# A change to a kernel

A Trainium2 kernel in Tile for eight cores. Each change is traced through the code before it is run; then its result is given, and at the end why.

## The inputs

From the reference program:

~~~python
kernel_name = 'mk_metaformer_d1_conv_nchw1024_r2_adc235'
~~~

The reference program's inputs, by name, type and shape, before any split over the cores:

~~~text
x: bfloat16 [4, 512, 24, 24]
L0_conv_global_token: bfloat16 [1, 1, 128]
L0_conv_in_proj_w: bfloat16 [512, 128]
L0_conv_conv_w: bfloat16 [256, 4]
L0_conv_conv_b: bfloat16 [256]
L0_conv_x_proj_w: bfloat16 [40, 256]
L0_conv_dt_proj_w: bfloat16 [256, 8]
L0_conv_dt_proj_b: bfloat16 [256]
L0_conv_A_log: bfloat16 [256, 16]
L0_conv_D: bfloat16 [256]
L0_conv_out_proj_w: bfloat16 [128, 256]
L0_ffn_memory_tokens: bfloat16 [256, 128, 512]
L0_ffn_memory_router: bfloat16 [512, 256]
~~~

## The kernel

This version passes the check below.

~~~python
import numpy as np
import concourse.bass as bass
from concourse import mybir
DT = mybir.dt
ACT = mybir.ActivationFunctionType
OP = mybir.AluOpType
F32, BF, F16, U32, I32 = DT.float32, DT.bfloat16, DT.float16, DT.uint32, DT.int32
UNITS = [384, 480, 480, 480, 480]
CHUNKS = [(0, 0, 384), (1, 0, 480), (2, 0, 480), (3, 0, 480), (4, 0, 288), (4, 288, 192)]
NST = 16
HW = 576
LOOK = 10
DVE_HC = set(range(92, 96))
LAG = 5
def input_shard_spec():
    batch = ("core_a", "core_b")
    return {
        "x": (batch, None, None, None),
        "L0_conv_dt_proj_w": ("hbm", None),
        "L0_conv_dt_proj_b": ("hbm",),
        "L0_conv_A_log": ("hbm", None),
        "L0_conv_D": ("hbm",),
        "L0_conv_out_proj_w": (None, "hbm"),
    }
def kernel(tc, ins, outs):
    nc = tc.nc
    x = ins["x"]
    out = outs[0]
    NU, NCH = len(UNITS), len(CHUNKS)
    ut0 = [sum(UNITS[:i]) for i in range(NU)]
    uhw0 = [t // 4 for t in ut0]
    unhw = [t // 4 for t in UNITS]
    cL = [c[2] for c in CHUNKS]
    nhw = [c // 4 for c in cL]
    hw0 = [sum(nhw[:i]) for i in range(NCH)]
    n8 = [n // 8 for n in nhw]
    groups = [list(range(8))]
    from contextlib import ExitStack
    es = ExitStack()
    with es:
        def sb(name, bufs=1):
            return es.enter_context(tc.tile_pool(name=name, bufs=bufs))
        cst = sb("cst")
        wk2 = sb("wk2", 2)
        wk3 = sb("wk3", 3)
        wk4 = sb("wk4", 4)
        wdA = sb("wdA", LOOK + 2)
        whc = sb("whc", LAG + 3)
        ps = es.enter_context(tc.tile_pool(name="ps", bufs=1, space=bass.MemoryType.PSUM))
        psd = es.enter_context(tc.tile_pool(name="psd", bufs=3, space=bass.MemoryType.PSUM))
        def misc(shape, name):
            return ps.tile(shape, F32, name=name, tag="misc", bufs=4)
        def py_tile(shape):
            return ps.tile(shape, F32, name="py", tag="py", bufs=1)
        rcv0 = cst.tile([128, 8, 4], F32, name="rcv0")
        snd1 = [cst.tile([128, 8, 4 * n8[i]], BF, name=f"snd1_{i}") for i in range(NCH)]
        rcv1 = [cst.tile([128, 8, 4 * n8[i]], BF, name=f"rcv1_{i}") for i in range(NCH)]
        res = [cst.tile([128, 16, nhw[i]], BF, name=f"res_{i}") for i in range(NCH)]
        snd2 = [cst.tile([128, 16, n8[i]], BF, name=f"snd2_{i}") for i in range(NCH)]
        rcv3 = cst.tile([128, 8, 256], BF, name="rcv3")
        cdram = [nc.dram_tensor(f"c_scr{i}", [NST, UNITS[i]], BF) for i in range(NU)]
        shared = [rcv0[:], rcv3[:]] + [t[:] for t in rcv1] + [t[:] for t in res]
        cc = es.enter_context(tc.collective(replica_groups=groups, shared_outs=shared, sems=2 + 2 * NCH))
        s_e0, s_e3 = cc.sems[0], cc.sems[1]
        s_e1 = cc.sems[2:2 + NCH]
        s_e2 = cc.sems[2 + NCH:2 + 2 * NCH]
        es.enter_context(tc.manual_schedule())
        xv = x[0].rearrange("(c r) h w -> c r (h w)", r=4)
        xt = cst.tile([128, 4, HW], BF, name="xt")
        alog = cst.tile([128, NST], BF, name="alog")
        nc.scalar.dma_start(out=alog[:], in_=ins["L0_conv_A_log"][:, :])
        nc.sync.dma_start(out=xt[:, :, 0:unhw[0]], in_=xv[:, :, 0:unhw[0]])
        w_all = cst.tile([128, 4, 128], BF, name="w_all")
        nc.sync.dma_start(out=w_all[:], in_=ins["L0_conv_in_proj_w"][:, :].rearrange("(b e) d -> e b d", b=4))
        cw_all = cst.tile([128, 2, 4], BF, name="cw_all")
        nc.scalar.dma_start(out=cw_all[:], in_=ins["L0_conv_conv_w"][:, :].rearrange("(b e) k -> e b k", b=2))
        cb_all = cst.tile([128, 2, 1], BF, name="cb_all")
        nc.scalar.dma_start(out=cb_all[:], in_=ins["L0_conv_conv_b"][:].rearrange("(b e o) -> e b o", b=2, o=1))
        tok = cst.tile([128, 1], BF, name="tok")
        nc.scalar.dma_start(out=tok[:], in_=ins["L0_conv_global_token"][0].rearrange("o d -> d o"))
        xw_all = cst.tile([40, 2, 128], BF, name="xw_all")
        nc.sync.dma_start(out=xw_all[:], in_=ins["L0_conv_x_proj_w"][:, :].rearrange("j (b e) -> j b e", b=2))
        dtw = cst.tile([128, 8], BF, name="dtw")
        nc.scalar.dma_start(out=dtw[:], in_=ins["L0_conv_dt_proj_w"][:, :])
        dtb = cst.tile([128, 1], BF, name="dtb")
        nc.scalar.dma_start(out=dtb[:], in_=ins["L0_conv_dt_proj_b"][:].unsqueeze(1))
        nc.sync.dma_start(out=xt[:, :, unhw[0]:HW], in_=xv[:, :, unhw[0]:HW])
        dD = cst.tile([128, 1], BF, name="dD")
        nc.sync.dma_start(out=dD[:], in_=ins["L0_conv_D"][:].unsqueeze(1))
        wo = cst.tile([128, 128], BF, name="wo")
        nc.sync.dma_start(out=wo[:], in_=ins["L0_conv_out_proj_w"][:, :])
        mk = np.ones((8, 128, 2), np.float32)
        for s in range(8):
            for ci in range(2):
                for j in range(n8[ci]):
                    if 1 <= hw0[ci] + s * n8[ci] + j <= 128:
                        mk[s, [b * n8[ci] + j for b in range(4)], ci] = 0.0
        rtr = cst.tile([128, 4, 256], BF, name="rtr")
        nc.sync.dma_start(out=rtr[:], in_=ins["L0_ffn_memory_router"][:, :].rearrange("(c r) m -> c r m", r=4))
        pid = nc.sync.partition_id()
        r64 = nc.sync.snap((pid % 2) * 64)
        lnmask = cst.tile([128, 2], F32, name="lnmask")
        nc.sync.dma_start(out=lnmask[:], in_=nc.inline_tensor(mk, "k_mk")[bass.ds(pid, 1)].rearrange("o k c -> (o k) c"))
        ident = cst.tile([128, 128], BF, name="ident")
        nc.gpsimd.memset(ident[:], 1.0)
        nc.gpsimd.affine_select(
            out=ident[:], in_=ident[:], pattern=[[-1, 128]], compare_op=OP.is_equal, fill=0.0, base=0, channel_multiplier=1
        )
        cM1 = cst.tile([128, 128], F16, name="cM1")
        nc.vector.memset(cM1[:], -1.0 / 512)
        cM1w = cst.tile([128, 512], F16, name="cM1w")
        nc.vector.memset(cM1w[:], 0.0)
        ones512 = cst.tile([128, 1], BF, name="ones512")
        nc.vector.memset(ones512[:], 1.0 / 512)
        vpid = nc.vector.partition_id()
        vhalf = nc.vector.snap(vpid % 2)
        vother = nc.vector.snap((vpid + 1) % 2)
        vbatch = nc.vector.snap(vpid // 2)
        xn = cst.tile([128, 4 + 2304], F16, name="xn")
        nc.vector.memset(xn[:, 0:3], 0.0)
        hst = cst.tile([128, NST, 480], BF, name="hst")
        uT = [cst.tile([128, 2, 514], F16, name=f"u{k}") for k in range(3)]
        dtuT = [cst.tile([128, 514], BF, name=f"dtu{k}") for k in range(2)]
        pads = [cst.tile([128, 4, 4, 128], BF, name=f"pad{k}") for k in range(2)]
        nc.gpsimd.memset(pads[0][:], 0.0)
        for t_ in uT:
            nc.gpsimd.memset(t_[:, :, 480:514], 0.0)
        for t_ in dtuT:
            nc.gpsimd.memset(t_[:, 480:514], 0.0)
        cM0 = cst.tile([128, 128], F16, name="cM0")
        nc.vector.tensor_scalar(out=cM0[:], in0=ident[:], scalar1=-1.0 / 512, scalar2=None, op0=OP.add)
        id16 = cst.tile([128, 128], F32, name="id16")
        nc.vector.tensor_scalar(out=id16[:], in0=ident[:], scalar1=1.0 / 16, scalar2=None, op0=OP.mult)
        halfid = cst.tile([128, 128], BF, name="halfid")
        nc.vector.tensor_scalar(out=halfid[:], in0=ident[:], scalar1=0.5, scalar2=None, op0=OP.mult)
        mask64 = cst.tile([128, 64], BF, name="mask64")
        nc.vector.tensor_tensor(mask64[:], ident[:, 0:64], ident[:, 64:128], op=OP.add)
        m32 = cst.tile([128, 32], BF, name="m32")
        nc.vector.tensor_tensor(m32[:], mask64[:, 0:32], mask64[:, 32:64], op=OP.add)
        mask32 = cst.tile([128, 32, 16], BF, name="mask32")
        nc.vector.tensor_copy(mask32[:], m32[:].unsqueeze(2).to_broadcast([128, 32, 16]))
        nc.gpsimd.memset(pads[1][:], 0.0)
        onesf = cst.tile([128, 128], F32, name="onesf")
        nc.gpsimd.memset(onesf[:], 1.0 / 512)
        one1 = cst.tile([1, 64], F32, name="one1")
        nc.gpsimd.memset(one1[:], 1.0)
        warm = cst.tile([128, 1], F32, name="warm")
        nc.scalar.activation(warm[:], ones512[:], ACT.Exp)
        ex0 = cst.tile([128, NST], F32, name="ex0")
        nc.scalar.activation(ex0[:], alog[:], ACT.Exp)
        nc.scalar.activation(warm[:], ones512[:], ACT.Silu)
        def spin(k):
            pw = misc([128, 512], "spin")
            for _ in range(k):
                nc.tensor.matmul(pw[:], cM1[:], cM1w[:], start=True, stop=True)
        st = {}
        def rsqrt16(v, eps, n, nm):
            a = wk3.tile([n, 1], F32, name=f"a_{nm}")
            y = wk3.tile([n, 3], F32, name=f"y_{nm}")
            b = wk3.tile([n, 2], F32, name=f"b_{nm}")
            nc.vector.tensor_scalar(out=a[:], in0=v, scalar1=eps, scalar2=None, op0=OP.add)
            yield 1
            nc.vector.tensor_scalar(
                out=y[:, 0:1].bitcast(I32), in0=a[:].bitcast(I32), scalar1=-0.5, scalar2=float(0x5F3759DF), op0=OP.mult, op1=OP.add
            )
            for k, c in ((0, 3.0), (1, 12.0)):
                yield 1
                nc.vector.scalar_tensor_tensor(out=b[:, k:k + 1], in0=y[:, k:k + 1], scalar=a[:], in1=y[:, k:k + 1], op0=OP.mult, op1=OP.mult)
                yield 1
                nc.vector.scalar_tensor_tensor(out=y[:, k + 1:k + 2], in0=b[:, k:k + 1], scalar=c, in1=y[:, k:k + 1], op0=OP.subtract, op1=OP.mult)
            return y[:, 2:3]
        def ln_in(j):
            n, h0_ = unhw[j], uhw0[j]
            pc = misc([128, 4, n], "pc")
            for r in range(4):
                for q in range(4):
                    nc.tensor.matmul(pc[:, r, :], (cM0 if q == r else cM1)[:], xt[:, q, h0_:h0_ + n], start=(q == 0), stop=(q == 3))
            sq = wk2.tile([128, 4, n], BF, name="sq")
            nc.scalar.activation(sq[:], pc[:], ACT.Square)
            yield 1
            pv = misc([128, 1 + n], "pv")
            for r in range(4):
                nc.tensor.matmul(pv[0:n, 0:1], sq[:, r, :], ones512[:], start=(r == 0), stop=(r == 3))
            yield 1
            y = yield from rsqrt16(pv[0:n, 0:1], 1e-6, n, "in")
            nc.tensor.matmul(pv[:, 1:1 + n], y.to_broadcast([n, 128]), id16[0:n, 0:n], start=True, stop=True)
            rsb = wk2.tile([128, n], F32, name="rsb")
            nc.scalar.activation(rsb[:], pv[:, 1:1 + n], ACT.Copy)
            yield 2
            xo = xn[:, 4 + ut0[j]:4 + ut0[j] + UNITS[j]].rearrange("p (h q w s) -> p q s h w", q=2, w=24, s=2)
            pcv = pc[:].rearrange("p (q s) (h w) -> p q s h w", q=2, w=24)
            rsv = rsb[:].rearrange("p (h w) -> p h w", w=24)
            for q in range(2):
                for s in range(2):
                    nc.vector.tensor_tensor(xo[:, q, s], pcv[:, q, s], rsv, op=OP.mult)
        def run_in(j):
            L = UNITS[j]
            o = 1 if j == 0 else 0
            lo = 0 if j == 0 else ut0[j] + 1
            Lc = L + o
            u = uT[j % 3]
            for b in range(2):
                pu = misc([128, Lc], "pu")
                for k in range(4):
                    nc.tensor.matmul(pu[:], wk[:, b, k, :], xn[:, lo + k:lo + k + Lc], start=(k == 0), stop=(k == 3))
                nc.scalar.activation(u[:, b, 0:Lc], pu[:], ACT.Silu, bias=cbf[:, b:b + 1])
            st[j] = dict(u=u, o=o, Lc=Lc)
        def z_of(j):
            L = UNITS[j]
            pz = misc([128, L], "pz")
            nc.tensor.matmul(pz[:], wzT[:], xn[:, 4 + ut0[j]:4 + ut0[j] + L], start=True, stop=True)
            g = wk4.tile([128, L], BF, name="g")
            nc.scalar.activation(g[:], pz[:], ACT.Silu)
            st[j]["g"] = g
        def dt_of(j):
            u, Lc = st[j]["u"], st[j]["Lc"]
            pd = misc([128, Lc], "pd")
            for b in range(2):
                nc.tensor.matmul(pd[:], wdt[:, b, :], u[:, b, 0:Lc], start=(b == 0), stop=(b == 1))
            dtt = wk4.tile([128, Lc], F32, name="dtt")
            nc.scalar.activation(dtt[:], pd[:], ACT.Softplus, bias=dtbf[:])
            st[j]["dt"] = dtt
        def c_of(j, eng):
            L, u, o = UNITS[j], st[j]["u"], st[j]["o"]
            pC = misc([16, L], "pC")
            for b in range(2):
                nc.tensor.matmul(pC[:], xwT[:, b, 24:40], u[:, b, o:o + L], start=(b == 0), stop=(b == 1))
            cs_ = wk2.tile([16, L], BF, name="c_sb")
            if eng is nc.vector:
                eng.tensor_copy(cs_[:], pC[:])
            else:
                eng.activation(cs_[:], pC[:], ACT.Copy)
            nc.sync.dma_start(out=cdram[j][:, :], in_=cs_[:])
            crep = wk2.tile([128, NST, L], BF, name="crep")
            for k in range(4):
                nc.sync.dma_start(
                    out=crep[:, 4 * k:4 * k + 4, :].rearrange("p n t -> p (n t)"),
                    in_=cdram[j][4 * k:4 * k + 4, :].rearrange("n t -> (n t)").unsqueeze(0).to_broadcast([128, 4 * L]),
                )
            st[j]["crep"] = crep
        def b_of(j, eng):
            L, u, o = UNITS[j], st[j]["u"], st[j]["o"]
            nb = (L + 127) // 128
            pB = misc([128, nb, 16], "pB")
            for k in range(nb):
                cs = slice(o + 128 * k, o + 128 * k + 128)
                for b in range(2):
                    nc.tensor.matmul(pB[:, k, :], u[:, b, cs], xwT[:, b, 8:24], start=(b == 0), stop=(b == 1))
            bT = wk2.tile([128, nb, 16], BF, name="bT")
            if eng is nc.vector:
                eng.tensor_copy(bT[:], pB[:])
            else:
                eng.activation(bT[:], pB[:], ACT.Copy)
            yield 2
            Bd = wk2.tile([128, nb, 32, 16], BF, name="Bd")
            for k in range(nb):
                nc.vector.tensor_tensor(Bd[:, k], mask32[:], bT[:, k:k + 1, :].to_broadcast([128, 32, 16]), op=OP.mult)
                yield 0
            st[j]["Bd"] = Bd
        def dtu_of(j, eng):
            L, u, o, Lc, dtt = UNITS[j], st[j]["u"], st[j]["o"], st[j]["Lc"], st[j]["dt"]
            nb = (L + 127) // 128
            dtu = dtuT[j % 2]
            eng.tensor_tensor(dtu[:, 0:Lc], dtt[:], u[:, 0, 0:Lc], op=OP.mult)
            yield 2
            pad = pads[j % 2]
            halves = (nc.scalar,) if eng is nc.gpsimd else (nc.vector, nc.scalar)
            pTs = []
            for e_ in halves:
                pT = misc([128, nb, 128], "pT")
                for k in range(nb):
                    nc.tensor.matmul(pT[:, k, :], dtu[:, o + 128 * k:o + 128 * k + 128], ident[:], start=True, stop=True)
                pTs.append(pT)
            for a in range(4):
                rows = slice(32 * a, 32 * a + 32)
                e_, pT = halves[a % len(halves)], pTs[a % len(halves)]
                if e_ is nc.scalar:
                    nc.scalar.activation(pad[rows, 0:nb, a, :], pT[rows], ACT.Copy)
                else:
                    e_.tensor_copy(pad[rows, 0:nb, a, :], pT[rows])
            st[j]["pad"] = pad
        def first_state():
            u, dtu = st[0]["u"], dtuT[0]
            pg = misc([128, 16], "pg")
            for b in range(2):
                nc.tensor.matmul(pg[:], u[:, b, 0:1].to_broadcast([128, 128]), xwT[:, b, 8:24], start=(b == 0), stop=(b == 1))
            dg = cst.tile([128, 1], F32, name="dg")
            nc.vector.tensor_copy(dg[:], dtu[:, 0:1])
            h0 = cst.tile([128, 16], F32, name="h0")
            nc.vector.tensor_scalar(out=h0[:], in0=pg[:], scalar1=dg[:], scalar2=None, op0=OP.mult)
            st["h"] = [h0[:, n:n + 1] for n in range(NST)]
        dAs, pbs, hcs = {}, {}, {}
        def decay(g):
            i, n = divmod(g, NST)
            j, off, L = CHUNKS[i]
            o = st[j]["o"] + off
            dA = wdA.tile([128, L], F32, name="dA")
            nc.scalar.activation(dA[:], st[j]["dt"][:, o:o + L], ACT.Exp, scale=Aneg[:, n:n + 1])
            dAs[g] = dA
        def inject(g):
            i, n = divmod(g, NST)
            j, off, L = CHUNKS[i]
            pb = psd.tile([128, L], F32, name="pb")
            pad, Bd = st[j]["pad"], st[j]["Bd"]
            for q in range(L // 32):
                k, a = divmod(q + off // 32, 4)
                nc.tensor.matmul(pb[:, 32 * q:32 * q + 32], pad[:, k, a, :], Bd[:, k, :, n], start=True, stop=True)
            pbs[g] = pb
        def scan(g):
            i, n = divmod(g, NST)
            j, off, L = CHUNKS[i]
            h = hst[:, n, 0:L]
            nc.vector.tensor_tensor_scan(h, dAs.pop(g)[:], pbs.pop(g)[:], st["h"][n], op0=OP.mult, op1=OP.add)
            st["h"][n] = hst[:, n, L - 1:L]
            hc = whc.tile([128, L], BF, name="hc")
            eng = nc.vector if g in DVE_HC else nc.gpsimd
            eng.tensor_tensor(hc[:], h, st[j]["crep"][:, n, off:off + L], op=OP.mult)
            hcs[g] = hc
        def readout(g):
            i, n = divmod(g, NST)
            j, off, L = CHUNKS[i]
            if n == 0:
                st["py", i] = py_tile([128, L])
                o = st[j]["o"] + off
                nc.tensor.matmul(st["py", i][:], diagD[:], st[j]["u"][:, 0, o:o + L], start=True, stop=False)
            nc.tensor.matmul(st["py", i][:], ident[:], hcs.pop(g)[:], start=False, stop=(n == NST - 1))
        def finish_chunk(i):
            j, off, L = CHUNKS[i]
            n = nhw[i]
            yg = wk2.tile([128, L], BF, name="yg")
            nc.vector.tensor_tensor(yg[:], st["py", i][:], st[j]["g"][:, off:off + L], op=OP.mult)
            yield 1
            po = misc([128, 4, n], "po")
            ygv = yg[:].rearrange("p (h q w s) -> p q s h w", q=2, w=24, s=2)
            for r in range(4):
                nc.tensor.matmul(po[:, r, :], woT[:], ygv[:, r // 2, r % 2], start=True, stop=False)
                nc.tensor.matmul(po[:, r, :], halfid[:], xt[:, r, hw0[i]:hw0[i] + n], start=False, stop=True)
            pov = po[:].rearrange("p r (s j) -> p s r j", s=8)
            nc.scalar.activation(snd1[i][:].rearrange("p s (r j) -> p s r j", r=4), pov, ACT.Copy)
            if i == 0:
                e0 = cst.tile([128, 4], F32, name="e0")
                nc.vector.tensor_copy(e0[:], po[:, :, 0])
            yield 1
            inc = cc.remote_dma_broadcast_einops(rcv1[i][:], snd1[i][:], remote_sem=s_e1[i], rearrange="R p S f -> S p R f")
            if i == 0:
                inc0 = cc.remote_dma_broadcast_einops(rcv0[:], e0[:], remote_sem=s_e0, repeat="R p f -> S p R f")
            yield 2
            cc.wait_inc(s_e1[i], inc, acquire=[rcv1[i][:]])
            if i == 0:
                cc.wait_inc(s_e0, inc0, acquire=[rcv0[:]])
            m = n8[i]
            k = 4 * m
            t = wk2.tile([128, 4, k], BF, name="t2")
            rv = rcv1[i][:].rearrange("p (b e) f -> p b e f", e=2)
            (nc.vector if i == NCH - 1 else nc.gpsimd).tensor_tensor(t[:], rv[:, :, 0], rv[:, :, 1], op=OP.add)
            tv = t[:].rearrange("p b (r j) -> p b r j", r=4)
            yield 1
            pc = misc([128, 4, 4, m], "pc2")
            for r in range(4):
                for q in range(4):
                    nc.tensor.matmul(pc[:, r], (cM0 if q == r else cM1)[:], tv[:, :, q, :], start=(q == 0), stop=(q == 3))
            sq = wk2.tile([128, 4, k], BF, name="sq2")
            nc.scalar.activation(sq[:], pc[:].rearrange("p r b j -> p r (b j)"), ACT.Square)
            yield 1
            pv = misc([128, 1 + k], "pv2")
            for r in range(4):
                nc.tensor.matmul(pv[0:k, 0:1], sq[:, r], ones512[:], start=(r == 0), stop=(r == 3))
            yield 1
            y = yield from rsqrt16(pv[0:k, 0:1], 1e-5, k, "out")
            if i < 2:
                ym = wk2.tile([k, 1], F32, name="ym")
                nc.vector.tensor_tensor(ym[:], y, lnmask[0:k, i:i + 1], op=OP.mult)
                y = ym[:]
            nc.tensor.matmul(pv[:, 1:1 + k], y.to_broadcast([k, 128]), id16[0:k, 0:k], start=True, stop=True)
            rs = wk2.tile([128, k], F32, name="rsb2")
            nc.scalar.activation(rs[:], pv[:, 1:1 + k], ACT.Copy)
            yield 2
            ln = wk2.tile([128, 4, 4, m], BF, name="ln2")
            nc.vector.tensor_tensor(
                ln[:].rearrange("p r b j -> p r (b j)"),
                pc[:].rearrange("p r b j -> p r (b j)"),
                rs[:].unsqueeze(1).to_broadcast([128, 4, k]),
                op=OP.mult,
            )
            yield 1
            (nc.vector if i == NCH - 1 else nc.gpsimd).tensor_tensor(
                snd2[i][:].rearrange("p (b r) j -> p b r j", r=4), ln[:].rearrange("p r b j -> p b r j"), tv, op=OP.add
            )
            inc = 0
            for q in range(2):
                a = slice(8 * q, 8 * q + 8)
                inc += cc.remote_dma_broadcast_einops(
                    res[i][:, a, :].rearrange("p a (s j) -> p a s j", s=8), snd2[i][:, a, :], remote_sem=s_e2[i],
                    repeat="R p a j -> S p a R j",
                )
            yield 4
            cc.wait_inc(s_e2[i], inc, acquire=[res[i][:]])
            if i >= 2:
                yield from store(i)
        ov = out.rearrange("b (c r) h w -> c b r (h w)", r=4)
        def store(i):
            for b in range(4):
                nc.sync.dma_start(out=ov[:, b, :, hw0[i]:hw0[i] + nhw[i]], in_=res[i][:, 4 * b:4 * b + 4, :])
            yield 0
        def router():
            own = rcv0[:].rearrange("p (b e) r -> p b e r", e=2)[:, bass.ds(vbatch, 1)]
            t0 = cst.tile([128, 4], F32, name="t0")
            nc.vector.tensor_tensor(t0[:], own[:, 0, 0], own[:, 0, 1], op=OP.add)
            yield 1
            yield 1
            pm = misc([128, 4], "pm")
            nc.tensor.matmul(pm[:, 0:4], onesf[:], t0[:], start=True, stop=True)
            mean = cst.tile([128, 1], F32, name="mean")
            nc.vector.reduce_sum(mean[:], pm[:], axis=mybir.AxisListType.X)
            yield 1
            xc = cst.tile([128, 4], F32, name="xc0")
            nc.vector.tensor_scalar(out=xc[:], in0=t0[:], scalar1=mean[:], scalar2=None, op0=OP.subtract)
            yield 1
            sq = cst.tile([128, 4], F32, name="sq0")
            nc.vector.tensor_tensor(sq[:], xc[:], xc[:], op=OP.mult)
            yield 1
            pv = misc([128, 4], "pv0")
            nc.tensor.matmul(pv[:], onesf[:], sq[:], start=True, stop=True)
            var = cst.tile([128, 1], F32, name="var0")
            nc.vector.reduce_sum(var[:], pv[:], axis=mybir.AxisListType.X)
            yield 1
            rstd = yield from rsqrt16(var[:], 1e-5, 128, "r")
            x0 = cst.tile([128, 4], F32, name="x0")
            nc.vector.tensor_scalar(out=x0[:], in0=xc[:], scalar1=rstd, scalar2=1.0 / 16, op0=OP.mult, op1=OP.mult)
            yield 1
            xh = cst.tile([128, 4], BF, name="xh")
            nc.vector.tensor_copy(xh[:], x0[:])
            yield 1
            xl = cst.tile([128, 4], BF, name="xl")
            nc.vector.tensor_tensor(xl[:], x0[:], xh[:], op=OP.subtract)
            yield 1
            psc = misc([1, 256], "psc")
            k = 0
            for v in (xh, xl):
                for r in range(4):
                    nc.tensor.matmul(psc[:], v[:, r:r + 1], rtr[:, r, :], start=(k == 0), stop=(k == 7))
                    k += 1
            sc = cst.tile([1, 256], F32, name="sc")
            nc.vector.tensor_copy(sc[:], psc[:])
            yield 1
            top = cst.tile([1, 8], F32, name="top")
            idx = cst.tile([1, 8], U32, name="idx")
            nc.vector.max(top[:], sc[:])
            yield 1
            nc.vector.max_index(idx[:], top[:], sc[:])
            yield 1
            nm = cst.tile([1, 1], F32, name="nm")
            nc.vector.tensor_scalar(out=nm[:], in0=top[:, 0:1], scalar1=-1.0, scalar2=None, op0=OP.mult)
            yield 1
            ex = cst.tile([1, 8], F32, name="ex")
            nc.scalar.activation(ex[:], top[:], ACT.Exp, bias=nm[:])
            yield 1
            sm = cst.tile([1, 1], F32, name="sm")
            nc.vector.reduce_sum(sm[:], ex[:], axis=mybir.AxisListType.X)
            yield 1
            rc = cst.tile([1, 1], F32, name="rc")
            nc.vector.reciprocal(rc[:], sm[:])
            yield 1
            wts = cst.tile([1, 2, 4], F32, name="wts")
            nc.vector.tensor_scalar(
                out=wts[:].rearrange("p e k -> p k e"), in0=ex[:].rearrange("p (k e) -> p k e", e=2), scalar1=rc[:], scalar2=None, op0=OP.mult
            )
            yield 1
            pw = misc([128, 4], "pwt")
            nc.tensor.matmul(pw[0:64, :], one1[:], wts[:, 0, :], start=True, stop=True)
            nc.tensor.matmul(pw[64:128, :], one1[:], wts[:, 1, :], start=True, stop=True)
            wcol = cst.tile([128, 4], F32, name="wcol")
            nc.vector.tensor_copy(wcol[:], pw[:])
            yield 1
            st["wcol"] = wcol
            mem = cst.tile([128, 4, 512], BF, name="mem")
            mt = ins["L0_ffn_memory_tokens"]
            for k in range(8):
                v = nc.sync.value_load(idx[0:1, k:k + 1], min_val=0, max_val=255)
                nc.sync.dma_start(
                    out=mem[64 * (k % 2):64 * (k % 2) + 64, k // 2, :],
                    in_=mt[bass.ds(v, 1), bass.ds(r64, 64), :].rearrange("o t d -> (o t) d"),
                )
            st["mem"] = mem
        def combine():
            mem, wcol = st["mem"], st["wcol"]
            wd = cst.tile([128, 4, 64], BF, name="wd")
            for k in range(4):
                nc.vector.tensor_scalar(out=wd[:, k, :], in0=mask64, scalar1=wcol[:, k:k + 1], scalar2=None, op0=OP.mult)
            yield 1
            pm = misc([128, 4, 64], "pmem")
            for r in range(4):
                for k in range(4):
                    nc.tensor.matmul(
                        pm[:, r, :], mem[:, k, :].rearrange("p (c r) -> p r c", r=4)[:, r], wd[:, k, :], start=(k == 0), stop=(k == 3)
                    )
            cm = cst.tile([128, 256], BF, name="cm")
            nc.scalar.activation(cm[:], pm[:].rearrange("p r t -> p (r t)"), ACT.Copy)
            yield 1
            inc = cc.remote_dma_broadcast_einops(rcv3[:], cm[:], remote_sem=s_e3, repeat="R p f -> S p R f")
            yield 6
            cc.wait_inc(s_e3, inc, acquire=[rcv3[:]])
            yield 1
            for i in range(2):
                lo, hi = max(1, hw0[i]), min(129, hw0[i] + nhw[i])
                for b in range(4):
                    for e in range(2):
                        a, z = max(lo, 1 + 64 * e), min(hi, 65 + 64 * e)
                        if a >= z:
                            continue
                        dst = res[i][:, 4 * b:4 * b + 4, a - hw0[i]:z - hw0[i]]
                        src = rcv3[:, 2 * b + e, :].rearrange("p (r t) -> p r t", r=4)[:, :, a - 1 - 64 * e:z - 1 - 64 * e]
                        nc.gpsimd.tensor_tensor(dst, dst, src, op=OP.add)
                        yield 1
                yield from store(i)
        def run(gen):
            for _ in gen:
                pass
        def step(gen, k=1):
            for _ in range(k):
                next(gen, None)
        spin(8)
        ln0 = ln_in(0)
        step(ln0)
        cwf = cst.tile([128, 2, 4], F32, name="cwf")
        wp = cst.tile([128, 2, 128], BF, name="wp")
        cbf = cst.tile([128, 2], F32, name="cbf")
        xwp = cst.tile([40, 2, 128], BF, name="xwp")
        wz = cst.tile([128, 128], BF, name="wz")
        order = ((0, vhalf), (1, vother))
        for s, v in order:
            nc.vector.tensor_copy(cwf[:, s:s + 1, :], cw_all[:, bass.ds(v, 1), :])
        step(ln0)
        diag = cst.tile([128, 2, 4, 128], BF, name="diag")
        def cdiag(s, k):
            nc.vector.tensor_scalar(out=diag[:, s, k, :], in0=ident[:], scalar1=cwf[:, s, k:k + 1], scalar2=None, op0=OP.mult)
        for k in range(4):
            cdiag(0, k)
        step(ln0)
        nc.vector.tensor_copy(wp[:, 0:1, :], w_all[:, bass.ds(vhalf, 1), :])
        step(ln0)
        nc.vector.tensor_copy(wp[:, 1:2, :], w_all[:, bass.ds(vother, 1), :])
        step(ln0)
        cdiag(1, 0)
        step(ln0)
        cdiag(1, 1)
        step(ln0)
        cdiag(1, 2)
        step(ln0)
        cdiag(1, 3)
        wk = cst.tile([128, 2, 4, 128], F16, name="wk")
        for s in range(2):
            pw = misc([128, 512], "pw")
            nc.tensor.matmul(pw[:], wp[:, s, :], diag[:, s].rearrange("p k e -> p (k e)"), start=True, stop=True)
            nc.scalar.activation(wk[:, s].rearrange("p k e -> p (k e)"), pw[:], ACT.Copy)
        for s, v in order:
            nc.vector.tensor_copy(cbf[:, s:s + 1].unsqueeze(2), cb_all[:, bass.ds(v, 1), :])
        nc.vector.tensor_copy(xn[:, 3:4], tok[:])
        step(ln0)
        for s, v in order:
            nc.vector.tensor_copy(xwp[:, s:s + 1, :], xw_all[:, bass.ds(v, 1), :])
        px = misc([128, 512], "px")
        for s in range(2):
            nc.tensor.matmul(px[:, 40 * s:40 * s + 40], xwp[:, s, :], ident[0:40, 0:40], start=True, stop=True)
        nc.tensor.matmul(px[0:8, 128:256], dtw[:], ident[:], start=True, stop=True)
        xwT = cst.tile([128, 2, 40], BF, name="xwT")
        nc.vector.tensor_copy(xwT[:], px[:, 0:80].rearrange("p (a b) -> p a b", a=2))
        dtwT = cst.tile([8, 128], BF, name="dtwT")
        nc.vector.tensor_copy(dtwT[:], px[0:8, 128:256])
        pdw = misc([128, 512], "pdw")
        for s in range(2):
            nc.tensor.matmul(pdw[:, 128 * s:128 * s + 128], xwp[0:8, s, :], dtwT[:], start=True, stop=True)
        wdt = cst.tile([128, 2, 128], F16, name="wdt")
        nc.vector.tensor_copy(wdt[:], pdw[:, 0:256].rearrange("p (a b) -> p a b", a=2))
        dtbf = cst.tile([128, 1], F32, name="dtbf")
        nc.vector.tensor_copy(dtbf[:], dtb[:])
        Aneg = cst.tile([128, NST], F32, name="Aneg")
        nc.vector.tensor_scalar(out=Aneg[:], in0=ex0[:], scalar1=-1.0, scalar2=None, op0=OP.mult)
        run_in(0)
        dt_of(0)
        c_of(0, nc.vector)
        run(b_of(0, nc.vector))
        run(dtu_of(0, nc.vector))
        first_state()
        ln1 = ln_in(1)
        Df = cst.tile([128, 1], F32, name="Df")
        nc.vector.tensor_copy(Df[:], dD[:])
        diagD = cst.tile([128, 128], BF, name="diagD")
        nc.vector.tensor_scalar(out=diagD[:], in0=ident[:], scalar1=Df[:], scalar2=None, op0=OP.mult)
        nc.vector.tensor_copy(wz[:].unsqueeze(1), w_all[:, bass.ds(vhalf + 2, 1), :])
        pt = misc([128, 512], "pt")
        nc.tensor.matmul(pt[:, 0:128], wz[:], ident[:], start=True, stop=True)
        nc.tensor.matmul(pt[:, 128:256], wo[:], ident[:], start=True, stop=True)
        wzT = cst.tile([128, 128], BF, name="wzT")
        woT = cst.tile([128, 128], BF, name="woT")
        def transposed():
            nc.scalar.activation(wzT[:], pt[:, 0:128], ACT.Copy)
            nc.scalar.activation(woT[:], pt[:, 128:256], ACT.Copy)
        total = NST * NCH
        due = []
        def fast(gen, k):
            for i, _ in enumerate(gen):
                if i % k == k - 1:
                    yield 1
        def at(g, gen):
            due.append([g, gen])
        def second():
            transposed()
            st["hold"] = True
            run_in(1)
            z_of(0)
            z_of(1)
            yield 1
            dt_of(1)
            st["hold"] = False
            yield from rest(1)
        def rest(j):
            c_of(j, nc.scalar)
            yield 1
            yield from dtu_of(j, nc.gpsimd if j > 1 else nc.vector)
            yield 1
            yield from b_of(j, nc.scalar)
        def silus(js):
            st["hold"] = True
            for j in js:
                run_in(j)
                yield 1
                z_of(j)
                yield 1
            for j in js:
                dt_of(j)
                yield 1
            st["hold"] = False
        at(0, fast(ln1, 2))
        at(6, second())
        at(8, ln_in(2))
        at(11, ln_in(3))
        at(18, silus([2, 3]))
        at(24, rest(2))
        at(34, rest(3))
        at(38, ln_in(4))
        at(49, silus([4]))
        at(54, rest(4))
        at(27, router())
        at(60, combine())
        for i in range(NCH):
            at(NST * (i + 1) + LAG + 1, finish_chunk(i))
        nxt = 0
        inject(0)
        inject(1)
        g = 0
        while g < total + LAG or due:
            for d in list(due):
                while d[0] <= g:
                    k = next(d[1], None)
                    if k is None:
                        due.remove(d)
                        break
                    d[0] += k
            while nxt < total and nxt <= g + LOOK and not st.get("hold") and "dt" in st.get(CHUNKS[nxt // NST][0], {}):
                decay(nxt)
                nxt += 1
            if g + 2 < total:
                inject(g + 2)
            if g < total:
                scan(g)
            if 0 <= g - LAG < total:
                readout(g - LAG)
            g += 1
~~~

## The check

Each version is built for the chip and then run in the instruction-level simulator with its race detector on. The run must end, and the outputs must be finite and agree with the reference within bounds. A version can fail by a data race, a semaphore race, a deadlock, NaN or inf, wrong values, a read of memory that it has not written, or a refusal by the build. The simulator fills memory that was never written with NaN and refuses most reads of bytes that still belong to an earlier tile. Tile gives a tile its slot at its first write; tiles of one tag take their slots in the order in which the code first writes them, while other ready work may be reordered; a deadlock over slots is found when the kernel is built.

## Change 1, to the kernel above

~~~diff
--- before.py
+++ after.py
@@ -73,17 +73,17 @@
         w_all = cst.tile([128, 4, 128], BF, name="w_all")
         nc.sync.dma_start(out=w_all[:], in_=ins["L0_conv_in_proj_w"][:, :].rearrange("(b e) d -> e b d", b=4))
         cw_all = cst.tile([128, 2, 4], BF, name="cw_all")
-        nc.scalar.dma_start(out=cw_all[:], in_=ins["L0_conv_conv_w"][:, :].rearrange("(b e) k -> e b k", b=2))
+        nc.sync.dma_start(out=cw_all[:], in_=ins["L0_conv_conv_w"][:, :].rearrange("(b e) k -> e b k", b=2))
         cb_all = cst.tile([128, 2, 1], BF, name="cb_all")
-        nc.scalar.dma_start(out=cb_all[:], in_=ins["L0_conv_conv_b"][:].rearrange("(b e o) -> e b o", b=2, o=1))
+        nc.sync.dma_start(out=cb_all[:], in_=ins["L0_conv_conv_b"][:].rearrange("(b e o) -> e b o", b=2, o=1))
         tok = cst.tile([128, 1], BF, name="tok")
-        nc.scalar.dma_start(out=tok[:], in_=ins["L0_conv_global_token"][0].rearrange("o d -> d o"))
+        nc.sync.dma_start(out=tok[:], in_=ins["L0_conv_global_token"][0].rearrange("o d -> d o"))
         xw_all = cst.tile([40, 2, 128], BF, name="xw_all")
         nc.sync.dma_start(out=xw_all[:], in_=ins["L0_conv_x_proj_w"][:, :].rearrange("j (b e) -> j b e", b=2))
         dtw = cst.tile([128, 8], BF, name="dtw")
-        nc.scalar.dma_start(out=dtw[:], in_=ins["L0_conv_dt_proj_w"][:, :])
+        nc.sync.dma_start(out=dtw[:], in_=ins["L0_conv_dt_proj_w"][:, :])
         dtb = cst.tile([128, 1], BF, name="dtb")
-        nc.scalar.dma_start(out=dtb[:], in_=ins["L0_conv_dt_proj_b"][:].unsqueeze(1))
+        nc.sync.dma_start(out=dtb[:], in_=ins["L0_conv_dt_proj_b"][:].unsqueeze(1))
         nc.sync.dma_start(out=xt[:, :, unhw[0]:HW], in_=xv[:, :, unhw[0]:HW])
         dD = cst.tile([128, 1], BF, name="dD")
         nc.sync.dma_start(out=dD[:], in_=ins["L0_conv_D"][:].unsqueeze(1))
@@ -164,7 +164,6 @@
                 out=y[:, 0:1].bitcast(I32), in0=a[:].bitcast(I32), scalar1=-0.5, scalar2=float(0x5F3759DF), op0=OP.mult, op1=OP.add
             )
             for k, c in ((0, 3.0), (1, 12.0)):
-                yield 1
                 nc.vector.scalar_tensor_tensor(out=b[:, k:k + 1], in0=y[:, k:k + 1], scalar=a[:], in1=y[:, k:k + 1], op0=OP.mult, op1=OP.mult)
                 yield 1
                 nc.vector.scalar_tensor_tensor(out=y[:, k + 1:k + 2], in0=b[:, k:k + 1], scalar=c, in1=y[:, k:k + 1], op0=OP.subtract, op1=OP.mult)
@@ -175,15 +174,18 @@
             for r in range(4):
                 for q in range(4):
                     nc.tensor.matmul(pc[:, r, :], (cM0 if q == r else cM1)[:], xt[:, q, h0_:h0_ + n], start=(q == 0), stop=(q == 3))
+            yield 1
             sq = wk2.tile([128, 4, n], BF, name="sq")
             nc.scalar.activation(sq[:], pc[:], ACT.Square)
             yield 1
             pv = misc([128, 1 + n], "pv")
             for r in range(4):
                 nc.tensor.matmul(pv[0:n, 0:1], sq[:, r, :], ones512[:], start=(r == 0), stop=(r == 3))
-            yield 1
+            yield 2
             y = yield from rsqrt16(pv[0:n, 0:1], 1e-6, n, "in")
+            yield 1
             nc.tensor.matmul(pv[:, 1:1 + n], y.to_broadcast([n, 128]), id16[0:n, 0:n], start=True, stop=True)
+            yield 1
             rsb = wk2.tile([128, n], F32, name="rsb")
             nc.scalar.activation(rsb[:], pv[:, 1:1 + n], ACT.Copy)
             yield 2
@@ -193,23 +195,25 @@
             for q in range(2):
                 for s in range(2):
                     nc.vector.tensor_tensor(xo[:, q, s], pcv[:, q, s], rsv, op=OP.mult)
-        def run_in(j):
+        def in_proj(j):
             L = UNITS[j]
             o = 1 if j == 0 else 0
             lo = 0 if j == 0 else ut0[j] + 1
             Lc = L + o
             u = uT[j % 3]
+            st[j] = dict(u=u, o=o, Lc=Lc)
             for b in range(2):
                 pu = misc([128, Lc], "pu")
                 for k in range(4):
                     nc.tensor.matmul(pu[:], wk[:, b, k, :], xn[:, lo + k:lo + k + Lc], start=(k == 0), stop=(k == 3))
+                yield 1
                 nc.scalar.activation(u[:, b, 0:Lc], pu[:], ACT.Silu, bias=cbf[:, b:b + 1])
-            st[j] = dict(u=u, o=o, Lc=Lc)
         def z_of(j):
             L = UNITS[j]
             pz = misc([128, L], "pz")
             nc.tensor.matmul(pz[:], wzT[:], xn[:, 4 + ut0[j]:4 + ut0[j] + L], start=True, stop=True)
-            g = wk4.tile([128, L], BF, name="g")
+            yield 1
+            g = wk3.tile([128, L], BF, name="g")
             nc.scalar.activation(g[:], pz[:], ACT.Silu)
             st[j]["g"] = g
         def dt_of(j):
@@ -217,6 +221,7 @@
             pd = misc([128, Lc], "pd")
             for b in range(2):
                 nc.tensor.matmul(pd[:], wdt[:, b, :], u[:, b, 0:Lc], start=(b == 0), stop=(b == 1))
+            yield 1
             dtt = wk4.tile([128, Lc], F32, name="dtt")
             nc.scalar.activation(dtt[:], pd[:], ACT.Softplus, bias=dtbf[:])
             st[j]["dt"] = dtt
@@ -225,6 +230,7 @@
             pC = misc([16, L], "pC")
             for b in range(2):
                 nc.tensor.matmul(pC[:], xwT[:, b, 24:40], u[:, b, o:o + L], start=(b == 0), stop=(b == 1))
+            yield 1
             cs_ = wk2.tile([16, L], BF, name="c_sb")
             if eng is nc.vector:
                 eng.tensor_copy(cs_[:], pC[:])
@@ -246,6 +252,7 @@
                 cs = slice(o + 128 * k, o + 128 * k + 128)
                 for b in range(2):
                     nc.tensor.matmul(pB[:, k, :], u[:, b, cs], xwT[:, b, 8:24], start=(b == 0), stop=(b == 1))
+            yield 1
             bT = wk2.tile([128, nb, 16], BF, name="bT")
             if eng is nc.vector:
                 eng.tensor_copy(bT[:], pB[:])
@@ -255,7 +262,7 @@
             Bd = wk2.tile([128, nb, 32, 16], BF, name="Bd")
             for k in range(nb):
                 nc.vector.tensor_tensor(Bd[:, k], mask32[:], bT[:, k:k + 1, :].to_broadcast([128, 32, 16]), op=OP.mult)
-                yield 0
+                yield k % 2
             st[j]["Bd"] = Bd
         def dtu_of(j, eng):
             L, u, o, Lc, dtt = UNITS[j], st[j]["u"], st[j]["o"], st[j]["Lc"], st[j]["dt"]
@@ -271,6 +278,7 @@
                 for k in range(nb):
                     nc.tensor.matmul(pT[:, k, :], dtu[:, o + 128 * k:o + 128 * k + 128], ident[:], start=True, stop=True)
                 pTs.append(pT)
+            yield 1
             for a in range(4):
                 rows = slice(32 * a, 32 * a + 32)
                 e_, pT = halves[a % len(halves)], pTs[a % len(halves)]
@@ -335,6 +343,7 @@
             for r in range(4):
                 nc.tensor.matmul(po[:, r, :], woT[:], ygv[:, r // 2, r % 2], start=True, stop=False)
                 nc.tensor.matmul(po[:, r, :], halfid[:], xt[:, r, hw0[i]:hw0[i] + n], start=False, stop=True)
+            yield 1
             pov = po[:].rearrange("p r (s j) -> p s r j", s=8)
             nc.scalar.activation(snd1[i][:].rearrange("p s (r j) -> p s r j", r=4), pov, ACT.Copy)
             if i == 0:
@@ -355,30 +364,37 @@
             (nc.vector if i == NCH - 1 else nc.gpsimd).tensor_tensor(t[:], rv[:, :, 0], rv[:, :, 1], op=OP.add)
             tv = t[:].rearrange("p b (r j) -> p b r j", r=4)
             yield 1
-            pc = misc([128, 4, 4, m], "pc2")
-            for r in range(4):
-                for q in range(4):
-                    nc.tensor.matmul(pc[:, r], (cM0 if q == r else cM1)[:], tv[:, :, q, :], start=(q == 0), stop=(q == 3))
+            def centered():
+                pc = misc([128, 4, 4, m], "pc2")
+                for r in range(4):
+                    for q in range(4):
+                        nc.tensor.matmul(pc[:, r], (cM0 if q == r else cM1)[:], tv[:, :, q, :], start=(q == 0), stop=(q == 3))
+                return pc[:].rearrange("p r b j -> p r (b j)")
+            pc = centered()
+            yield 1
             sq = wk2.tile([128, 4, k], BF, name="sq2")
-            nc.scalar.activation(sq[:], pc[:].rearrange("p r b j -> p r (b j)"), ACT.Square)
+            nc.scalar.activation(sq[:], pc, ACT.Square)
             yield 1
             pv = misc([128, 1 + k], "pv2")
             for r in range(4):
                 nc.tensor.matmul(pv[0:k, 0:1], sq[:, r], ones512[:], start=(r == 0), stop=(r == 3))
-            yield 1
+            yield 2
             y = yield from rsqrt16(pv[0:k, 0:1], 1e-5, k, "out")
             if i < 2:
                 ym = wk2.tile([k, 1], F32, name="ym")
                 nc.vector.tensor_tensor(ym[:], y, lnmask[0:k, i:i + 1], op=OP.mult)
                 y = ym[:]
+            if i < NCH - 1:
+                pc = centered()
             nc.tensor.matmul(pv[:, 1:1 + k], y.to_broadcast([k, 128]), id16[0:k, 0:k], start=True, stop=True)
+            yield 1
             rs = wk2.tile([128, k], F32, name="rsb2")
             nc.scalar.activation(rs[:], pv[:, 1:1 + k], ACT.Copy)
             yield 2
             ln = wk2.tile([128, 4, 4, m], BF, name="ln2")
             nc.vector.tensor_tensor(
                 ln[:].rearrange("p r b j -> p r (b j)"),
-                pc[:].rearrange("p r b j -> p r (b j)"),
+                pc,
                 rs[:].unsqueeze(1).to_broadcast([128, 4, k]),
                 op=OP.mult,
             )
@@ -407,9 +423,9 @@
             t0 = cst.tile([128, 4], F32, name="t0")
             nc.vector.tensor_tensor(t0[:], own[:, 0, 0], own[:, 0, 1], op=OP.add)
             yield 1
-            yield 1
             pm = misc([128, 4], "pm")
             nc.tensor.matmul(pm[:, 0:4], onesf[:], t0[:], start=True, stop=True)
+            yield 2
             mean = cst.tile([128, 1], F32, name="mean")
             nc.vector.reduce_sum(mean[:], pm[:], axis=mybir.AxisListType.X)
             yield 1
@@ -421,6 +437,7 @@
             yield 1
             pv = misc([128, 4], "pv0")
             nc.tensor.matmul(pv[:], onesf[:], sq[:], start=True, stop=True)
+            yield 2
             var = cst.tile([128, 1], F32, name="var0")
             nc.vector.reduce_sum(var[:], pv[:], axis=mybir.AxisListType.X)
             yield 1
@@ -440,6 +457,7 @@
                 for r in range(4):
                     nc.tensor.matmul(psc[:], v[:, r:r + 1], rtr[:, r, :], start=(k == 0), stop=(k == 7))
                     k += 1
+            yield 2
             sc = cst.tile([1, 256], F32, name="sc")
             nc.vector.tensor_copy(sc[:], psc[:])
             yield 1
@@ -454,7 +472,7 @@
             yield 1
             ex = cst.tile([1, 8], F32, name="ex")
             nc.scalar.activation(ex[:], top[:], ACT.Exp, bias=nm[:])
-            yield 1
+            yield 2
             sm = cst.tile([1, 1], F32, name="sm")
             nc.vector.reduce_sum(sm[:], ex[:], axis=mybir.AxisListType.X)
             yield 1
@@ -469,6 +487,7 @@
             pw = misc([128, 4], "pwt")
             nc.tensor.matmul(pw[0:64, :], one1[:], wts[:, 0, :], start=True, stop=True)
             nc.tensor.matmul(pw[64:128, :], one1[:], wts[:, 1, :], start=True, stop=True)
+            yield 2
             wcol = cst.tile([128, 4], F32, name="wcol")
             nc.vector.tensor_copy(wcol[:], pw[:])
             yield 1
@@ -556,7 +575,7 @@
         for s, v in order:
             nc.vector.tensor_copy(cbf[:, s:s + 1].unsqueeze(2), cb_all[:, bass.ds(v, 1), :])
         nc.vector.tensor_copy(xn[:, 3:4], tok[:])
-        step(ln0)
+        run(ln0)
         for s, v in order:
             nc.vector.tensor_copy(xwp[:, s:s + 1, :], xw_all[:, bass.ds(v, 1), :])
         px = misc([128, 512], "px")
@@ -576,9 +595,9 @@
         nc.vector.tensor_copy(dtbf[:], dtb[:])
         Aneg = cst.tile([128, NST], F32, name="Aneg")
         nc.vector.tensor_scalar(out=Aneg[:], in0=ex0[:], scalar1=-1.0, scalar2=None, op0=OP.mult)
-        run_in(0)
-        dt_of(0)
-        c_of(0, nc.vector)
+        run(in_proj(0))
+        run(dt_of(0))
+        run(c_of(0, nc.vector))
         run(b_of(0, nc.vector))
         run(dtu_of(0, nc.vector))
         first_state()
@@ -604,45 +623,26 @@
                     yield 1
         def at(g, gen):
             due.append([g, gen])
-        def second():
-            transposed()
+        def unit(j):
             st["hold"] = True
-            run_in(1)
-            z_of(0)
-            z_of(1)
-            yield 1
-            dt_of(1)
+            yield from in_proj(j)
+            if j == 1:
+                transposed()
+                yield from z_of(0)
+            yield from z_of(j)
+            yield from dt_of(j)
             st["hold"] = False
-            yield from rest(1)
-        def rest(j):
-            c_of(j, nc.scalar)
-            yield 1
-            yield from dtu_of(j, nc.gpsimd if j > 1 else nc.vector)
-            yield 1
-            yield from b_of(j, nc.scalar)
-        def silus(js):
-            st["hold"] = True
-            for j in js:
-                run_in(j)
-                yield 1
-                z_of(j)
-                yield 1
-            for j in js:
-                dt_of(j)
-                yield 1
-            st["hold"] = False
-        at(0, fast(ln1, 2))
-        at(6, second())
-        at(8, ln_in(2))
-        at(11, ln_in(3))
-        at(18, silus([2, 3]))
-        at(24, rest(2))
-        at(34, rest(3))
-        at(38, ln_in(4))
-        at(49, silus([4]))
-        at(54, rest(4))
-        at(27, router())
-        at(60, combine())
+            at(g, c_of(j, nc.scalar))
+            at(g, b_of(j, nc.scalar))
+            at(g + 1, dtu_of(j, nc.gpsimd if j > 1 else nc.vector))
+        at(0, fast(ln1, 3))
+        at(4, unit(1))
+        for j in range(2, NU):
+            b = NST * (j - 2)
+            at(b + 10, ln_in(j))
+            at(b + 21, unit(j))
+        at(30, router())
+        at(66, combine())
         for i in range(NCH):
             at(NST * (i + 1) + LAG + 1, finish_chunk(i))
         nxt = 0
~~~

### Trace

1. Hunks in order.
 - Five weight loads move from `nc.scalar` to `nc.sync`; destinations are unchanged.
 - `rsqrt16` loses one yield per round.
 - `ln_in` gains yields, so `pc` and `pv` (tag `misc`, 4 PSUM slots) live over other ticks.
 - `run_in` becomes generator `in_proj`, which sets `st[j]` first. `z_of`, `dt_of`, `c_of`, `b_of` and `dtu_of` yield between matmul and evacuation. `g` moves to `wk3`, 3 slots.
 - `finish_chunk` yields more, and `centered()` computes the centred tile twice for `i < NCH - 1`.
 - `router` yields between PSUM writes and reads.
 - The prelude uses `run(...)`. `unit(j)` replaces `second`, `rest` and `silus`, and start ticks change.

2. Loads. Do the moved loads still precede their readers? Each tile keeps one DMA writer traced before its reader, and HWDGE accepts both issuing engines (the Trainium skill, DMA page). Plain copies with no cast; closed.

3. Prelude. `ln0` now has nine yields: after pc, sq, pv, three in rsqrt, after y, after the `pv` matmul, after rsb. Eight `step(ln0)` calls remain before `run(ln0)`, so the two `pw` tiles are made with `pc` and `pv` live: four, since `spin` has no reader. `run(ln0)` writes `xn` before `run(in_proj(0))`. `tok` enters `xn[:, 3:4]` earlier. Closed.

4. `ln1` and `unit(1)`. `fast(ln1, 3)` yields at the third, sixth and ninth inner yield, so the `xn` writes are traced at tick 3. `at(4, unit(1))` reads them at 4. Live in `misc` at tick 0: `pt`, pc, pv, three. At 4 and 5: `pt` and `pu`. At 6 `transposed()` reads `pt` before `z_of(0)` reads `wzT`. `woT` is first read at 23. Closed.

5. Names and closures. Does `at(g, c_of(...))` in `unit` see the loop's `g`? `unit` never assigns `g`, so it is the enclosing counter. The loop walks `list(due)`, so new entries start one tick later. `unit(1)`: pu at 4 and 5, pz at 6 and 7, pd at 8, `dt` at 9. At 10 `c_of` and `b_of` (due 9) run through their first yield and evacuate. `dtu_of` multiplies and sleeps to 12.

6. Is `Bd` there for `inject`? Tick 12: blocks 0 and 1; 13: blocks 2 and 3; 14: `st["Bd"]` set. `inject(16)` is called at g=14, after the due list. `pad` is set at 13, `crep` at 10 against `scan(16)`. The same spacing holds for `unit(2)` (starts 21, ends 25, `Bd` at 30, `inject(32)` at 30), `unit(3)` (46 and 46) and `unit(4)` (62 and 62). Exact, but due work precedes inject.

7. Does `hold` starve `scan`? By tick 3 `nxt` is 14; hold lasts through 8, where scan needs dA[8]. At 9 decay resumes. For unit 2, `nxt` is 31 at tick 20 and hold ends at 25. At most 11 `dA` are live of 12. Closed.

8. `ln_in` order. `ln_in(2)`: pc 10, sq 11, pv 12, rsqrt 14 to 17, matmul 18, rsb 19, xn 21. It stands before `unit(2)` in `due`, so the write is traced first. `ln_in(3)` ends at 37 and `ln_in(4)` at 53, each just ahead of its unit. Closed.

9. Rotating buffers. `g` on three slots: g(3) is written at about 40 over g(0), whose reader `yg` is at 22; g(4) near 56 over g(1), read at 38. `Bd(2)` at 28 replaces `Bd(0)`, last injected at 13; `Bd(3)` at 44 follows inject 31 at tick 29. Pad 0 at 61 follows inject 47 at 45. `crep(4)` at 58 replaces unit 2's, last scanned at 47. `u0` is rewritten at 38 after readout 0 at tick 5. Closed.

10. `misc` counts by tick.
 - Tick 12: pc, pv of `ln_in(2)` and two `pT`, four; both `pT` drain at 13.
 - Tick 28: pc, pv of `ln_in(3)`, fc0's pc, one `pT`, four.
 - Tick 31: pc, pv, fc0's pv, router's `pm`, four; `pm` drains at 33.
 - Tick 35: `ln_in(3)` drains pv first, then `centered()` makes three; tick 36 adds `pv0`, four.
 - Tick 44: `ln_in(4)` pc and pv, fc1's pc, one `pT`, four.
 - Tick 45: router, at `psc = misc([1, 256], "psc")`, stands before fc1 and `dtu_of` in `due`. That is a fifth tile.

11. Does the fifth tile close a cycle? `psc` matmuls wait for a slot. fc1's first pc has one reader, the Square activation into `sq2`, traced later in tick 45. It needs only pc matmuls issued earlier on TensorE, a `sq2` slot and ScalarE progress. The pad copies out of `pT` likewise need only earlier matmuls. Neither needs `psc`, nor a later `misc` tile, and router places nothing on ScalarE that needs `psc` before Square. So TensorE waits for ScalarE, and ScalarE waits only for finished TensorE work: a stall, no cycle.

12. The remaining counts. At 46 fc1's pv joins pc, pv and `psc`: four; `psc` drains at 47. At 51 `ln_in(4)` drains pv before fc1 recomputes. At 56: `po`, `pd` and router's `pwt`, three. fc2 uses 60 to 70 beside `combine` at 67; at most about three. Closed.

13. Recomputed `pc`. Is `tv` still intact at the second `centered()`? `t2` has two slots: fc0's t spans 27 to 39, fc1's begins at 43. Same operands give the same values. Separate `misc` tiles are separate banks, so the `start=True` clear, which covers a bank and its quadrants (the Trainium skill, PSUM page), does not reach `pv`. In `pv`, column 0 is read by `rsqrt16` before the broadcast matmul, and finished data survives a bit clear. Closed.

14. Collective and router. `rcv0` is acquired by fc0 at 27; router reads at 30. `mem` is set at 59; `combine` starts at 66. It edits `res[0]` and `res[1]` from 75, after their waits at 43 and 59. Each chunk keeps its own semaphore and send buffer. Closed.

15. DVE chains in `rsqrt16`: y then b now follow back to back. The Trainium skill warns that a same-engine read-after-write needs a semaphore, and Tile derives it from the tile accesses. Closed.

16. Weighing: every read has its writer traced first, slots rotate late enough, and the riskiest new access is `psc` taking a fifth `misc` slot at tick 45. It is closed by `nc.scalar.activation(sq[:], pc, ACT.Square)`, which frees a slot independently. A pass is forecast, with a slot deadlock at build as the residual risk.

Verdict before the run: it passes the check (chance of passing: 79 in 100).

### Result

The version passed the check.

## Why change 1 passed

A near version failed with a data race:

~~~text
concourse.bass_interp.WorkerRaceCondition: Worker process crashed during simulation: 2 (exit code 1)
Worker 2 raised bass_rust.RaceCondition: Multi-core race on rcv0_118: prior op issued by core 1, current op issued by core 1 (detected on core 1)
READ(rcv0_118) without proper synchronization with prior op WRITE(rcv0_118) that updates collective_0_88 to 2, but this READ only waited on collective_0_88 >= 0.
[cut]
~~~

From that version to this one:

~~~diff
--- before.py
+++ after.py
@@ -642,6 +642,6 @@
             at(b + 10, ln_in(j))
             at(b + 21, unit(j))
-        at(27, router())
-        at(62, combine())
+        at(30, router())
+        at(66, combine())
         for i in range(NCH):
             at(NST * (i + 1) + LAG + 1, finish_chunk(i))
~~~

The place where the two versions part is the router's read of `rcv0`. `cc.wait_inc(s_e0, inc0, acquire=[rcv0[:]])` is only a declaration. Of this core's accesses to the buffer named in `acquire=`, just those traced after it wait for the count; this is a settled fact of the tools. So the read in `router()` must be traced later than that line.

`finish_chunk(0)` starts at 22. The change adds a `yield 1` after the `po` matmuls, so the sends move to 25 and, after `yield 2`, the declaration falls at 27. In the kernel before the change it fell at 26, and `at(27, router())` protected the read by one tick.

With 27 kept, both are due in the same tick. `at(27, router())` stands before the loop that queues `finish_chunk`, and the kernel's loop walks `list(due)` in order. The reads `own[:, 0, 0]` and `own[:, 0, 1]` are therefore traced before the declaration. This matches the message: a READ of `rcv0_118` that "only waited on collective_0_88 >= 0" against a write updating it to 2. The message names the buffer but no instruction; the router's add is the buffer's only reader.

`at(30, router())` puts the read three ticks after the declaration. `at(66, combine())` does not bear on `rcv0`.

On a chip. No chip run of this version is shown, and a pass in the simulator leaves that open.

The trace in hindsight. Step 14 decided it: "`rcv0` is acquired by fc0 at 27; router reads at 30" is the ordering the near version lacked. It did not note that a router due at 27 would run first in that tick. Step 16 ranked `psc` as the riskiest access, whereas the near run points to `rcv0`. Recounted and confirmed: the five live `misc` tiles at 45, `mem` at 59, the edits of `res` from 75, and the waits at 43 and 59. The pass settles at the build that the fifth tile closes no slot cycle, and that `Bd` is ready for `inject(16)`, `inject(32)`, `inject(48)` and `inject(64)`.

To carry over. When added yields shift a generator that declares a `cc.wait_inc`, recount its tick against each separately scheduled reader of the acquired buffer, and settle ties by the order of entries in `due`.
